# A change to a kernel

A Trainium2 kernel in raw Bass. Each change is traced through the code before it is run; then its result is given, and at the end why.

## The inputs

The reference program's inputs, by name, type and shape:

~~~text
x: float32 [2, 512, 128]
ctx_768: float32 [2, 32, 96]
mask_BxS_bf0: bool [2, 512]
mask_BxS2_bf0: bool [2, 32]
L0_xattn_ln1_w: float32 [128]
L0_xattn_ln1_b: float32 [128]
L0_xattn_qkv_w: float32 [128, 384]
L0_xattn_qkv_b: float32 [384]
L0_xattn_proj_w: float32 [128, 128]
L0_xattn_proj_b: float32 [128]
L0_xattn_ln2_w: float32 [128]
L0_xattn_ln2_b: float32 [128]
L0_xattn_q_w: float32 [128, 128]
L0_xattn_q_b: float32 [128]
L0_xattn_k_w: float32 [96, 128]
L0_xattn_k_b: float32 [128]
L0_xattn_v_w: float32 [96, 128]
L0_xattn_v_b: float32 [128]
L0_xattn_out_w: float32 [128, 128]
L0_xattn_out_b: float32 [128]
L0_xattn_ln3_w: float32 [128]
L0_xattn_ln3_b: float32 [128]
L0_xattn_mlp1_w: float32 [128, 512]
L0_xattn_mlp1_b: float32 [512]
L0_xattn_mlp2_w: float32 [512, 128]
L0_xattn_mlp2_b: float32 [128]
L1_xattn_Wq1: float32 [128, 1024]
L1_xattn_Wk1: float32 [128, 1024]
L1_xattn_Wv1: float32 [128, 1024]
L1_xattn_Wo1: float32 [1024, 128]
L1_xattn_bo1: float32 [128]
L1_xattn_Wq2: float32 [128, 1024]
L1_xattn_Wk2: float32 [96, 1024]
L1_xattn_Wv2: float32 [96, 1024]
L1_xattn_Wo2: float32 [1024, 128]
L1_xattn_bo2: float32 [128]
L1_xattn_Wp: float32 [128, 1024]
L1_xattn_bp: float32 [1024]
L1_xattn_W2: float32 [512, 128]
L1_xattn_b2: float32 [128]
L1_xattn_g1: float32 [128]
L1_xattn_be1: float32 [128]
L1_xattn_g2: float32 [128]
L1_xattn_be2: float32 [128]
L1_xattn_g3: float32 [128]
L1_xattn_be3: float32 [128]
L2_xattn_wq1: float32 [1024, 128]
L2_xattn_wk1: float32 [1024, 128]
L2_xattn_wv1: float32 [1024, 128]
L2_xattn_wo1: float32 [128, 1024]
L2_xattn_bo1: float32 [128]
L2_xattn_wq2: float32 [1024, 128]
L2_xattn_wk2: float32 [1024, 96]
L2_xattn_wv2: float32 [1024, 96]
L2_xattn_wo2: float32 [128, 1024]
L2_xattn_bo2: float32 [128]
L2_xattn_w_geglu: float32 [1024, 128]
L2_xattn_b_geglu: float32 [1024]
L2_xattn_w_ffout: float32 [128, 512]
L2_xattn_b_ffout: float32 [128]
L2_xattn_ln1_g: float32 [128]
L2_xattn_ln1_b: float32 [128]
L2_xattn_ln2_g: float32 [128]
L2_xattn_ln2_b: float32 [128]
L2_xattn_ln3_g: float32 [128]
L2_xattn_ln3_b: float32 [128]
L3_xattn_n1_w: float32 [128]
L3_xattn_n1_b: float32 [128]
L3_xattn_n2_w: float32 [128]
L3_xattn_n2_b: float32 [128]
L3_xattn_n3_w: float32 [128]
L3_xattn_n3_b: float32 [128]
L3_xattn_q1_w: float32 [128, 1024]
L3_xattn_k1_w: float32 [128, 1024]
L3_xattn_v1_w: float32 [128, 1024]
L3_xattn_o1_w: float32 [1024, 128]
L3_xattn_o1_b: float32 [128]
L3_xattn_q2_w: float32 [128, 1024]
L3_xattn_k2_w: float32 [96, 1024]
L3_xattn_v2_w: float32 [96, 1024]
L3_xattn_o2_w: float32 [1024, 128]
L3_xattn_o2_b: float32 [128]
L3_xattn_ff1_w: float32 [128, 1024]
L3_xattn_ff1_b: float32 [1024]
L3_xattn_ff2_w: float32 [512, 128]
L3_xattn_ff2_b: float32 [128]
~~~

## The kernel

This version passes the check below. Parts that the changes do not touch are left out, as marked.

~~~python
import concourse.bass as bass
from concourse import mybir
from contextlib import ExitStack
B, T, C = 2, 512, 128
NT = B * T // 128
TB = T // 128
S, CE = 32, 96
H = 16
D0 = C // H
D = 64
HID = 512
FC = HID // 128
G0 = 4
NG = H // G0
TURNS = H // 2
# ... lines 16 to 20 left out
        self.engine, self.semaphore, self.base, self.n = engine, semaphore, 0, 0
# ... lines 22 to 34 left out
def decoder_stack_kernel(nc, x_in, ctx_t, tgt_mask, enc_mask, consts, w0_qk, w0, wk0, vec0, rows0,
# ... lines 36 to 42 left out
    SCALE = float(D) ** -0.5
# ... lines 44 to 46 left out
    with ctx:
        def sb(name, shape, dt=f32):
            return ctx.enter_context(nc.sbuf_tensor(name, shape, dt))
        def sem(name):
            return ctx.enter_context(nc.semaphore(name))
# ... lines 52 to 70 left out
        wl0 = sb("wl0", [128, 4 * C + HID + FC * C])
        w0_v, w0_proj, w0_qT, w0_out = (wl0[:, n * C:(n + 1) * C] for n in range(4))
        w0_m1 = wl0[:, 4 * C:4 * C + HID]
        w0_m2 = wl0[:, 4 * C + HID:4 * C + 2 * HID].rearrange("p (j c) -> p j c", j=FC)
        wkv0 = sb("wkv0", [CE, 2 * C])
        v0 = sb("v0", [128, 13])
        r0 = sb("r0", [128, 4, C])
        wc = sb("wc", [CE, 2, H * D])
        wx = sb("wx", [128, H // 2, 2 * C])
        wf = sb("wf", [128, 2 * HID + FC * C])
        w_p, w_2 = wf[:, 0:2 * HID], wf[:, 2 * HID:].rearrange("p (j c) -> p j c", j=FC)
        vl = sb("vl", [128, 14])
        rl = sb("rl", [128, 3, C])
        Wh = sb("Wh", [128, 2, C], f32r)
        Wl = sb("Wl", [128, 2, C], f32r)
        QX = sb("QX", [128, 4, T], f32r)
        KX = sb("KX", [128, 4, T], f32r)
# ... lines 88 to 94 stand in the diff
        Gm = sb("Gm", [128, B, H * S])
        Um = sb("Um", [128, B, 4, C])
        cross_bias = sb("cross_bias", [1, B, H * S])
        em8 = sb("em8", [1, B, S], u8)
        em = sb("em", [1, B, S])
        keepn = sb("keepn", [1, B, S])
        poison = sb("poison", [1, 3 * B])
        cmax = sb("cmax", [128, 2, H])
        csum = sb("csum", [128, 2, H])
        crec = sb("crec", [128, 2, H])
        Ec = sb("Ec", [128, 2, H * S])
        Vaug = sb("Vaug", [128, NT, H, D0 + 1])
        Vg = sb("Vg", [128, 2, TB, G0, 32])
        OS = K2T[:, :, :].rearrange("p j k -> p (j k)")
        QH, KH, QX0 = QX[:, 0, :], QX[:, 1, :], QX[:, 2, :]
        KX0, QM = KX[:, 0:2, :], KX[:, 2:4, :]
        Qt = sb("Qt", [128, T])
        Kt = sb("Kt", [128, T])
        mcol0 = sb("mcol0", [128, TB, 128])
        room = sb("room", [128, 2 * G0 * TB * T])
        P0 = room[:, :].rearrange("p (u j k) -> p u j k", u=2, j=G0)
# ... lines 116 to 122 stand in the diff
        gl = room[:, 8192:8192 + 2 * T].rearrange("p (u t) -> p u t", u=2)
        P2T = room[:, 9216:9216 + 2 * 512].rearrange("p (u j t) -> p u j t", u=2, j=4)
        rden0 = sb("rden0", [128, 2, TB * G0])
        O0 = sb("O0", [128, NT, C])
        OT0 = room[:, 10240:10240 + NT * 128]
        tm8 = sb("tm8", [1, B, T], u8)
        eps = sb("eps", [128, NT])
        pool_pad, dve_pad = sb("pool_pad", [128, 1]), sb("dve_pad", [128, 1])
        tmr = sb("tmr", [1, B, T], bf16)
        onehot = sb("onehot", [1, 128], bf16)
        km8 = sb("km8", [128, NT], u8)
        keep = sb("keep", [128, NT])
        ps = ctx.enter_context(nc.psum_tensor("ps", [128, 8, 512], f32))
        consts_loaded, x_loaded, masks_loaded = sem("consts_loaded"), sem("x_loaded"), sem("masks_loaded")
        w0_loaded, wqk_loaded = sem("w0_loaded"), sem("wqk_loaded")
        wa_loaded = sem("wa_loaded")
        cross_loaded, ff_loaded, vec_loaded = sem("cross_loaded"), sem("ff_loaded"), sem("vec_loaded")
        zeroed, setup_done = sem("zeroed"), sem("setup_done")
        dve_step, pool_step, pad_written = sem("dve_step"), sem("pool_step"), sem("pad_written")
        ln_var, ln_rstd, ln_xhat = sem("ln_var"), sem("ln_rstd"), sem("ln_xhat")
        ln_turned, ln_hT, ln_hi, ln_lo = sem("ln_turned"), sem("ln_hT"), sem("ln_hi"), sem("ln_lo")
        bias_added = sem("bias_added")
        bf_done, masks_done = sem("bf_done"), sem("masks_done")
        v0_ready, v0_done = sem("v0_ready"), sem("v0_done")
        blocks_done, qb_ready, cross_bias_done = sem("blocks_done"), sem("qb_ready"), sem("cross_bias_done")
        q0_ready, q0_hi, q0_done = sem("q0_ready"), sem("q0_hi"), sem("q0_done")
        k0_ready, k0_hi, k0_done = sem("k0_ready"), sem("k0_hi"), sem("k0_done")
        d0_ready, d0_max = sem("d0_ready"), sem("d0_max")
        m0_ready, m0_done = sem("m0_ready"), sem("m0_done")
        s0_ready, s0_exp, s0_masked = sem("s0_ready"), sem("s0_exp"), sem("s0_masked")
        vg_done, o0_ready, o0_copied = sem("vg_done"), sem("o0_ready"), sem("o0_copied")
        o0_turned, o0_done = sem("o0_turned"), sem("o0_done")
        ot0_ready, ot0_done, proj_ready, proj_added = sem("ot0_ready"), sem("ot0_done"), sem("proj_ready"), sem("proj_added")
        w_hi, w_lo = sem("w_hi"), sem("w_lo")
        qk_ready, qk_hi, qk_lo = sem("qk_ready"), sem("qk_hi"), sem("qk_lo")
        v_ready, v_done = sem("v_ready"), sem("v_done")
# ... lines 159 to 164 stand in the diff
        c_ready, c_sub, c_exp, c_rec, c_norm = sem("c_ready"), sem("c_sub"), sem("c_exp"), sem("c_rec"), sem("c_norm")
        ct_ready, ct_done, co_ready, c_added = sem("ct_ready"), sem("ct_done"), sem("co_ready"), sem("c_added")
        f_ready, f_gelu, f_u = sem("f_ready"), sem("f_gelu"), sem("f_u")
        fo_ready, ff_added = sem("fo_ready"), sem("ff_added")
        stored = sem("stored")
        block = ctx.enter_context(nc.Block())
        ATTN, CROSS, FF = range(3)
        UNITS = H * B
        UNITS0 = NG * B
        LAST = TURNS - 1
        def half_nth(L, part, b):
            return (L * 3 + part) * B + b + 1
        def nth(l, i, k, per, e):
            return (l * UNITS + i * 4 + k) * per + e + 1
        def qk_nth(l, i, k, per=1, e=0):
            return nth(l, i, k, per, e) + 2 * per
        def couple_nth(l, i, b):
            return (l * TURNS + i) * B + b + 1
# ... lines 183 to 190 left out
        def cols_of(b):
            return slice(b * T, (b + 1) * T)
        @block.sync
        def _(sp):
# ... lines 195 to 201 left out
            def layer_loads(l, first):
                layer = bass.ds(l, 1)
                if not first:
# ... lines 205 to 209 left out
                if first:
# ... lines 211 to 215 left out
                if not first:
# ... lines 217 to 221 left out
            with sp.Fori(1, NG) as g:
                sp.wait_ge(k0_done, g * B)
                sp.dma_start(wqk[:, :], w0_qk[bass.ds(g, 1), :, :].rearrange("a p n -> (a p) n"))\
                  .then_inc(wqk_loaded, 16)
            layer_loads(0, True)
            with sp.Fori(1, LOOP_LAYERS) as l:
                layer_loads(l, False)
            for b in range(B):
                sp.wait_ge(ff_added, LOOP_LAYERS * B + b + 1)
                sp.dma_start(out_dram[:, rows_of(b), :], x[:, rows_of(b), :]).then_inc(stored, 16)
            sp.wait_ge(stored, 16 * B)
        @block.gpsimd
        def _(pool):
            steps = Steps(pool, pool_step)
            with nc.allow_non_contiguous_dma(reason="a mask of one byte per token, tokens onto partitions"):
                pool.dma_start(km8[:, :], tgt_mask.rearrange("b (t p) -> p (b t)", p=128)).then_inc(masks_loaded, 16)
            pool.dma_start(tm8[:, :, :], tgt_mask.rearrange("(a b) t -> a b t", a=1)).then_inc(masks_loaded, 16)
            pool.dma_start(em8[:, :, :], enc_mask.rearrange("(a b) s -> a b s", a=1)).then_inc(masks_loaded, 16)
            pool.memset(mhalf[:, :], -0.5).then_inc(zeroed, 1)
            pool.memset(eps[:, :], EPS).then_inc(zeroed, 1)
# ... lines 242 to 248 stand in the diff
            pool.memset(ones[:, :], 1.0).then_inc(setup_done, 1)
            pool.memset(ones_row[:, :], 1.0).then_inc(setup_done, 1)
            pool.memset(onehot[:, :].rearrange("p (j r) -> p j r", r=32)[:, :, ROW_MASK:ROW_MASK + 1], 1.0)\
                .then_inc(setup_done, 1)
            def inverse_std(L, part):
                for b in range(B):
                    pool.wait_ge(ln_var, half_nth(L, part, b))
                    steps.add(pool.tensor_tensor(veps[:, rows_of(b)], mv[:, rows_of(b), 1], eps[:, rows_of(b)],
                                                 ALU.add))
                    steps.wait()
                    pool.tensor_tensor(rstd[:, rows_of(b)], veps[:, rows_of(b)], mhalf[:, rows_of(b)], ALU.pow)\
                        .then_inc(ln_rstd, 1)
            def add_bias(L, part, row):
                for b in range(B):
                    pool.wait_ge(ln_xhat, half_nth(L, part, b))
                    pool.tensor_tensor(x[:, rows_of(b), :], x[:, rows_of(b), :],
                                       row.unsqueeze(1).to_broadcast([128, TB, C]), ALU.add).then_inc(bias_added, 1)
            def normalise_cross(L):
                for n in range(NT):
                    pool.wait_ge(c_rec, L * NT + n + 1)
                    p = Pc[:, n % 2, :].rearrange("p (h s) -> p h s", s=S)
                    pool.tensor_tensor(p, p, crec[:, n % 2, :].unsqueeze(2).to_broadcast([128, H, S]),
                                       ALU.mult).then_inc(c_norm, 1)
            def zero_diagonal(u, b):
                for t in range(TB):
# ... lines 274 to 277 left out
                    blk = P0[:, b, :, t * T + t * 128:t * T + (t + 1) * 128]
# ... lines 279 to 283 left out
            with pool.Fori(0, NG) as g:
# ... lines 285 to 291 left out
            with pool.Fori(0, LOOP_LAYERS) as l:
                kept = steps.enter(l, 3 * B + 2 * UNITS)
                for part in (ATTN, CROSS, FF):
# ... lines 295 to 298 left out
                    if part == ATTN:
                        with pool.Fori(0, TURNS) as i:
                            kept_i = steps.enter(i, 8)
                            for k in range(4):
                                pool.wait_ge(s_exp, nth(l, i, k, 2, 1))
                                steps.add(pool.tensor_tensor(Psum[:, k, :], Pt[:, k, 0, :], Pt[:, k, 1, :], ALU.add))
                                steps.wait()
                                steps.add(pool.tensor_tensor(Psum[:, k, :], Psum[:, k, :], Pt[:, k, 2, :], ALU.add))
                                steps.wait()
                                pool.tensor_tensor(Psum[:, k, :], Psum[:, k, :], Pt[:, k, 3, :], ALU.add)\
# ... lines 309 to 314 left out
        def _(act):
# ... lines 316 to 325 left out
            def turn_out(L, n):
# ... lines 327 to 329 left out
                act.activation(P2T[:, n % 2, :, :].rearrange("p j t -> p (j t)"), ps[:, 2 + n % 2, :],
                               ACT.Copy).then_inc(ct_done, 1)
# ... lines 332 to 346 left out
            for b in range(B):
                act.wait_ge(g_ready, b + 1)
                act.activation(Gm[:, b, :], ps[:, b, :], ACT.Copy).then_inc(g_done, 1)
            for b in range(B):
                act.wait_ge(u_ready, b + 1)
                act.activation(Um[:, b, :, :].rearrange("p j c -> p (j c)"), ps[:, 4 + b, :], ACT.Copy)\
# ... lines 353 to 359 left out
            def exps0(u, b, t):
                for j2 in range(2):
                    act.wait_ge(s0_ready, (u * TB + t) * 2 + j2 + 1)
                    act.activation(P0[:, b, 2 * j2:2 * j2 + 2, t * T + t * 128:(t + 1) * T],
                                   ps[:, 2 + 2 * j2:4 + 2 * j2, 0:T - t * 128], ACT.Exp, scale=SCALE0)\
                       .then_inc(s0_exp, 1)
            def sums_out(u):
                act.wait_ge(o0_ready, u + 1)
                act.activation(OS, ps[:, 7, :], ACT.Copy).then_inc(o0_copied, 1)
            def unit0_act(u, b, first=False, last=False):
# ... lines 370 to 376 left out
                if not first:
                    sums_out(u - 1)
            q_hi(0)
            k_hi(0)
            unit0_act(0, 0, first=True)
            unit0_act(1, 1)
            with act.Fori(1, NG - 1) as g:
# ... lines 384 to 387 left out
            sums_out(UNITS0 - 1)
            for b in range(B):
                act.wait_ge(ot0_ready, b + 1)
                act.activation(OT0[:, cols_of(b)], ps[:, b, :], ACT.Copy).then_inc(ot0_done, 1)
# ... lines 392 to 400 left out
            with act.Fori(0, LOOP_LAYERS) as l:
                for n, dst in enumerate((K2T, V2T)):
                    act.wait_ge(kv2_ready, 1 + l * 2 + n + 1)
                    act.activation(dst[:, :, :].rearrange("p j k -> p (j k)"), ps[:, n, :], ACT.Copy)\
                       .then_inc(kv2_done, 1)
                for r in range(2):
                    act.wait_ge(g_ready, B + l * 2 + r + 1)
                    for b in range(B):
                        src = ps[:, 2 + r, :].rearrange("p (j b s) -> p j b s", b=B, s=S)[:, :, b, :]
                        half = Gm[:, b, r * 256:(r + 1) * 256].rearrange("p (j s) -> p j s", s=S)
                        act.activation(half, src, ACT.Copy).then_inc(g_done, 1)
                for r in range(2):
                    act.wait_ge(u_ready, B + l * 2 + r + 1)
                    act.activation(Um[:, :, 2 * r:2 * r + 2, :],
                                   ps[:, 4 + r, :].rearrange("p (b j c) -> p b j c", b=B, j=2), ACT.Copy)\
                       .then_inc(u_done, 1)
                def weights_hi(i, n):
                    act.activation(Wh[:, n, :], of_pair(i, n), ACT.Copy).then_inc(w_hi, 1)
                def halves(e):
                    return slice(64 * e, 64 * e + 64), slice(64 - 64 * e, 128 - 64 * e)
                def q_hi_parts(i, k, slot):
                    act.wait_ge(qk_ready, qk_nth(l, i, k))
                    for e in range(2):
                        own = halves(e)[0]
                        act.activation(QX[own, slot + e, :], ps[own, 6, :], ACT.Copy)
                        act.activation(QB[own, slot + e, :], ps[own, 6, :], ACT.Copy).then_inc(qk_hi, 1)
                def k_hi_parts(i, k, slot):
                    act.wait_ge(qk_ready, qk_nth(l, i, k))
                    for e in range(2):
                        own, other = halves(e)
                        act.activation(KX[own, slot + e, :], ps[own, 6, :], ACT.Copy)
                        act.activation(KX[other, slot + e, :], ps[own, 6, :], ACT.Copy).then_inc(qk_hi, 1)
                def v_out(i, b):
                    act.wait_ge(v_ready, couple_nth(l, i, b))
                    act.activation(V[:, b, :, :].rearrange("p t c -> p (t c)"), ps[:, 6, :], ACT.Copy)\
                       .then_inc(v_done, 1)
                def exps(i, k, e):
# ... lines 438 to 445 stand in the diff
                    exps(i, k, 1)
                    if i is not LAST and k in (1, 2):
                        weights_hi(i + 1, k - 1)
                    if more and k % 2 == 1:
                        v_out(*((i, 1) if k == 1 else (i + 1, 0)))
                act.wait_ge(wa_loaded, l * 16 + 16)
                for n in range(2):
                    weights_hi(0, n)
                act.wait_ge(vec_loaded, l * 32 + 32)
                finish_ln(l + 1, ATTN, vl[:, 0:1], vl[:, 1:2], l)
# ... lines 456 to 466 stand in the diff
                for b in range(B):
                    for j in range(FC):
                        n = b * FC + j
                        act.wait_ge(f_ready, (l + 1) * B * FC + n + 1)
                        act.activation(gl[:, n % 2, :], ps[:, 2 * (n % 2), :], ACT.Gelu, bias=vl[:, 10 + j:11 + j])\
                           .then_inc(f_gelu, 1)
        @block.vector
        def _(dve):
            steps = Steps(dve, dve_step)
            def layer_norm(L, part, x_ready, x_nth, l=None):
                for b in range(B):
                    dve.wait_ge(x_ready, x_nth(b))
                    for n in range(b * TB, (b + 1) * TB):
                        ins = dve.bn_stats(stats[:, n, :], x[:, n, :])
                    steps.add(ins)
                    steps.wait()
                    dve.memset(dve_pad[:, :], 0.0)
# ... lines 484 to 486 left out
                for b in range(B):
                    dve.wait_ge(ln_rstd, half_nth(L, part, b))
                    for n in range(b * TB, (b + 1) * TB):
                        ins = dve.tensor_scalar(xhat[:, n, :], x[:, n, :], mv[:, n, 0:1], rstd[:, n:n + 1],
                                                ALU.subtract, ALU.mult)
# ... lines 492 to 498 left out
            def cross_dve(L):
# ... lines 500 to 509 left out
                def sums(n):
# ... lines 511 to 516 left out
                    dve.reciprocal(crec[:, n % 2, :], csum[:, n % 2, :]).then_inc(c_rec, 1)
# ... lines 518 to 520 left out
                    dve.tensor_tensor(x[:, n, :], ps[:, 4 + n % 2, 0:C], x[:, n, :], ALU.add).then_inc(c_added, 1)
                for n in range(NT):
                    softmax(n)
                    if n >= 1:
                        sums(n - 1)
                    if n >= 3:
                        add_out(n - 3)
                sums(NT - 1)
                for n in range(NT - 3, NT):
                    add_out(n)
            def ff_out(L):
                for b in range(B):
                    dve.wait_ge(bias_added, half_nth(L, FF, b))
                    dve.wait_ge(fo_ready, L * B + b + 1)
                    dve.tensor_tensor(x[:, rows_of(b), :], ps[:, 4 + b, :].rearrange("p (t c) -> p t c", c=C),
                                      x[:, rows_of(b), :], ALU.add).then_inc(ff_added, 1)
            dve.wait_ge(consts_loaded, 32)
# ... lines 538 to 543 stand in the diff
            steps.add(dve.tensor_scalar(em[:, :, :], em8[:, :, :], -BIG, None, ALU.mult))
            steps.add(dve.tensor_scalar(keepn[:, :, :], em8[:, :, :], -1.0, 1.0, ALU.mult, ALU.add))
            steps.wait()
            steps.add(dve.tensor_reduce(poison[:, 0:B], keepn[:, :, :], X, ALU.add))
            steps.wait()
            steps.add(dve.reciprocal(poison[:, B:2 * B], poison[:, 0:B]))
            steps.wait()
            steps.add(dve.tensor_scalar(poison[:, 2 * B:3 * B], poison[:, B:2 * B], 0.0, None, ALU.mult))
            dve.wait_ge(kv2_done, 2)
            for b in range(B):
                for src, dst in ((K2T, Ec), (V2T, Pc)):
                    ins = dve.tensor_tensor(dst[:, b, :].rearrange("p (h s) -> p h s", s=S),
                                            src[:, 0, b * S:(b + 1) * S].unsqueeze(1).to_broadcast([128, H, S]),
                                            head_mask.unsqueeze(2).to_broadcast([128, H, S]), ALU.mult)
                ins.then_inc(blocks_done, 1)
            dve.wait_ge(w0_loaded, 64)
            for b in range(B):
# ... lines 561 to 567 left out
                for t in range(TB):
                    n = b * TB + t
                    dve.tensor_scalar(Vaug[:, n, :, 0:D0], Vaug[:, n, :, 0:D0], keep[:, n:n + 1], None, ALU.mult)
# ... lines 571 to 580 left out
            def q_part(u):
                dve.wait_ge(q0_hi, u + 1)
                steps.add(dve.tensor_scalar(Qt[:, :], ps[:, 6, :], wqk[:, 256:257], tQ, ALU.add, ALU.mult))
                steps.wait()
                dve.scalar_tensor_tensor(out=QX0[:, :], in0=QH[:, :].bitcast(f32), scalar=sQ, in1=Qt[:, :],
                                         op0=ALU.mult, op1=ALU.add).then_inc(q0_done, 1)
            def k_part(u, parity):
                dve.wait_ge(k0_hi, u + 1)
                steps.add(dve.tensor_scalar(Kt[:, :], ps[:, 6, :], wqk[:, 257:258], tK, ALU.add, ALU.mult))
                steps.wait()
                dve.scalar_tensor_tensor(out=KX0[:, parity, :], in0=KH[:, :].bitcast(f32), scalar=sK, in1=Kt[:, :],
                                         op0=ALU.mult, op1=ALU.add).then_inc(k0_done, 1)
# ... lines 593 to 599 left out
            def outputs0(u, heads, cols, b):
# ... lines 601 to 603 left out
                steps.add(dve.reciprocal(r, o[:, :, :, D0]))
                steps.wait()
                for t in range(TB):
                    ins = dve.tensor_tensor(O0[:, b * TB + t, cols].rearrange("p (j d) -> p j d", d=D0),
                                            o[:, t, :, 0:D0], r[:, t, :].unsqueeze(2).to_broadcast([128, G0, D0]),
                                            ALU.mult)
# ... lines 610 to 615 left out
                for t in range(TB):
                    ins = dve.tensor_copy(Vg[:, b, t, :, 0:D0 + 1], Vaug[:, b * TB + t, heads_at(g), :])
                ins.then_inc(vg_done, 1)
            def heads_at(g):
                return bass.ds(g * G0, G0)
            def cols_at(g):
                return bass.ds(g * (G0 * D0), G0 * D0)
            def unit0(g, b, first=False, last=False, normalise=True):
                u = g * B + b
                dve.wait_ge(m0_ready, u + 1)
                dve.tensor_tensor(QM[:, b, :], ps[:, 6, :], QX0[:, :].bitcast(f32), ALU.add).then_inc(m0_done, 1)
                if normalise:
                    outputs0(u - 2, heads_at(g - 1), cols_at(g - 1), b)
                if not last:
                    dve.wait_ge(m0_done, u + 1)
                    q_part(u + 1)
                    k_part(u + 1, (b + 1) % 2)
# ... lines 633 to 639 stand in the diff
            maxima0(0)
            unit0(0, 0, first=True, normalise=False)
            unit0(0, 1, normalise=False)
            with dve.Fori(1, NG - 1) as g:
                kept = steps.enter(g - 1, 6)
                unit0(g, 0)
                unit0(g, 1)
                steps.leave(kept, NG - 2)
            unit0(NG - 1, 0)
            unit0(NG - 1, 1, last=True)
            for b in range(B):
                outputs0(UNITS0 - B + b, heads_at(NG - 1), cols_at(NG - 1), b)
            for b in range(B):
                dve.wait_ge(bias_added, half_nth(0, ATTN, b))
                dve.wait_ge(proj_ready, b + 1)
                dve.tensor_tensor(x[:, rows_of(b), :], ps[:, 2 + b, :].rearrange("p (t c) -> p t c", c=C),
                                  x[:, rows_of(b), :], ALU.add).then_inc(proj_added, 1)
# ... lines 657 to 660 left out
            with dve.Fori(0, LOOP_LAYERS) as l:
# ... lines 662 to 664 left out
                    dve.tensor_tensor(Wl[:, n, :], of_pair(i, n), Wh[:, n, :].bitcast(f32),
                                      ALU.subtract).then_inc(w_lo, 1)
                for n in range(2):
                    weights_lo(0, n)
                layer_norm(l + 1, ATTN, ff_added, lambda b: l * B + b + 1, l)
                def lo_parts(i, k, slot):
                    dve.wait_ge(qk_hi, qk_nth(l, i, k, 2, 1))
                    for e in range(2):
                        own, other = slice(64 * e, 64 * e + 64), slice(64 - 64 * e, 128 - 64 * e)
                        if k % 2 == 0:
                            ins = dve.tensor_tensor(QX[other, slot + e, :], ps[own, 6, :],
                                                    QX[own, slot + e, :].bitcast(f32), ALU.subtract)
                        else:
                            ins = dve.tensor_tensor(KB[own, slot + e, :], ps[own, 6, :],
                                                    KX[own, slot + e, :].bitcast(f32), ALU.subtract)
                    ins.then_inc(qk_lo, 1)
                def maximum(i, k, t):
# ... lines 682 to 692 stand in the diff
                                      x[:, rows_of(b), :], ALU.add).then_inc(o_done, 1)
                def unit(i, k, first=False, last=False):
                    e = k % 2
                    before = (i - 1, 1) if k == 1 else (i, 0) if k == 3 else None
                    if first and k == 1:
                        before = None
                    dve.wait_ge(m_ready, nth(l, i, k, 1, 0))
                    dve.tensor_tensor(QB[64 - 64 * e:64 - 64 * e + TB, k, :].rearrange("p (t q) -> p t q", t=TB),
                                      ps[0:TB, 4, 0:128].unsqueeze(1).to_broadcast([TB, TB, 128]),
# ... lines 702 to 718 stand in the diff
                lo_parts(0, -2, 0)
                lo_parts(0, -1, 0)
                for t in range(TB):
                    maximum(0, 0, t)
                for k in range(4):
                    unit(0, k, first=True)
                with dve.Fori(1, LAST) as i:
                    for k in range(4):
# ... lines 727 to 732 stand in the diff
                cross_dve(l + 1)
                layer_norm(l + 1, FF, c_added, lambda b: (l + 1) * NT + (b + 1) * TB)
                for b in range(B):
                    for j in range(FC):
                        n = b * FC + j
                        dve.wait_ge(f_gelu, (l + 1) * B * FC + n + 1)
                        dve.scalar_tensor_tensor(out=uT[:, b, j, :], in0=ps[:, 2 * (n % 2) + 1, :],
                                                 scalar=vl[:, 6 + j:7 + j], in1=gl[:, n % 2, :],
                                                 op0=ALU.add, op1=ALU.mult).then_inc(f_u, 1)
                ff_out(l + 1)
                steps.leave(kept_l, LOOP_LAYERS)
        @block.tensor
        def _(pe):
            def turn_ln(L, part):
                for b in range(B):
                    pe.wait_ge(ln_xhat, half_nth(L, part, b))
                    for t in range(TB):
# ... lines 750 to 849 left out
            def turned_scores(u, b, t, fresh):
                for j2 in range(2):
                    if not (fresh and t == 0):
                        pe.wait_ge(s0_exp, (u * TB + t) * 2 + j2 - 1)
                    for jj in range(2):
                        rows_j = slice(32 * (2 * j2 + jj), 32 * (2 * j2 + jj) + 32)
                        mm = pe.matmul(ps[:, 2 + 2 * j2 + jj, 0:T - t * 128], KX0[rows_j, b, t * 128:(t + 1) * 128],
                                       QM[rows_j, b, t * 128:T], start=True, stop=True)
                    mm.then_inc(s0_ready, 1)
            pieces0 = [(j, s) for j in range(G0) for s in range(TB)]
            def weighted0(b, pieces):
                for j, s in pieces:
                    mm = pe.matmul(ps[32 * j:32 * j + 32, 7, s * 128:T], Vg[:, b, s, j, :],
                                   P0[:, b, j, s * T + s * 128:(s + 1) * T], start=s == 0, stop=s == TB - 1)
# ... lines 864 to 869 left out
            def unit0(u, b, first=False, last=False, next_group=None, turns=True):
# ... lines 871 to 881 left out
                turned_scores(u, b, 0, first)
                if not last:
                    k_proj(u + 1, (b + 1) % 2)
                if not first:
                    pe.wait_ge(s0_masked, u * TB)
                    pe.wait_ge(vg_done, u)
                    if turns:
                        pe.wait_ge(o0_done, u - 1)
                for t in range(1, TB):
                    turned_scores(u, b, t, False)
                    if not first:
                        weighted0((b + 1) % 2, pieces0[t - 1:t])
                if not first:
                    weighted0((b + 1) % 2, pieces0[3:4])
                for e in range(TB * G0):
                    if not last:
                        row_max_scores(u + 1, (b + 1) % 2, e // G0, e % G0, False)
                    if not first and e < 12:
                        mm = weighted0((b + 1) % 2, pieces0[4 + e:5 + e])
                if not first:
# ... lines 902 to 908 stand in the diff
            pe.wait_ge(u_done, B)
            pe.wait_ge(wqk_loaded, 16)
            q_proj(0, 0)
            k_proj(0, 0)
            for e in range(TB * G0):
                row_max_scores(0, 0, e // G0, e % G0, e < 2)
            unit0(0, 0, first=True, turns=False)
            unit0(1, 1, next_group=1, turns=False)
            with pe.Fori(1, NG - 1) as g:
                unit0(g * B, 0)
                unit0(g * B + 1, 1, next_group=g + 1)
            unit0(UNITS0 - 2, 0)
            unit0(UNITS0 - 1, 1, last=True)
            turn_sums(UNITS0 - 2)
            pe.wait_ge(s0_masked, UNITS0 * TB)
            pe.wait_ge(vg_done, UNITS0)
            pe.wait_ge(o0_done, UNITS0 - 1)
# ... lines 926 to 943 left out
            with pe.Fori(0, LOOP_LAYERS) as l:
# ... lines 945 to 980 left out
                                       start=True, stop=True)
                    mm.then_inc(v_ready, 1)
                def row_max_scores(i, k, t, fresh=False):
                    if not fresh:
                        pe.wait_ge(d_max, nth(l, i, k, TB, t) - 2)
                    pe.matmul(ps[:, 4 + t % 2, :], QX[:, k % 4, t * 128:(t + 1) * 128], KX[:, k % 4, :],
                              start=True, stop=True).then_inc(d_ready, 1)
                def turned_scores(i, k, e, fresh):
                    if e == 0:
                        pe.wait_ge(m_done, nth(l, i, k, 1, 0))
                    if not fresh:
                        pe.wait_ge(s_exp, nth(l, i, k, 2, e) - 2)
                    for s in range(2 * e, 2 * e + 2):
                        keys = slice(s * 128, (s + 1) * 128)
                        pe.matmul(ps[:, s, :], KX[:, k, keys], QX[:, k, :], start=True, stop=False)
                        mm = pe.matmul(ps[:, s, :], KB[:, k, keys], QB[:, k, :], start=False, stop=True)
# ... lines 997 to 1010 stand in the diff
                        mm = pe.matmul(ps[:, 7, t * C:(t + 1) * C], On[:, t * 128:(t + 1) * 128], of_pair(i, 3),
                                       start=True, stop=True)
                    mm.then_inc(op_ready, 1)
                def unit(i, k, first=False, last=False):
                    b, e = k // 2, k % 2
                    before = (i, 0) if b == 1 else None if first else (i - 1, 1)
                    none_before = first and k == 0
                    more = not (i is LAST and k >= 2)
                    pe.wait_ge(d_max, nth(l, i, k, TB, TB - 1))
                    pe.transpose(ps[0:TB, 4, 0:128], mcol[:, 0:TB], ident).then_inc(m_ready, 1)
                    if e == 0:
                        if before:
                            pe.wait_ge(s_exp, nth(l, i, k - 1, 2, 1))
                            if not (first and b == 1):
# ... lines 1025 to 1061 stand in the diff
                pe.wait_ge(ln_lo, (l + 1) * B)
                project(0, -2)
                pe.wait_ge(qk_lo, qk_nth(l, 0, -2))
                project(0, -1)
                pe.wait_ge(qk_lo, qk_nth(l, 0, -1))
                values(0, 0)
                pe.wait_ge(u_done, B + (l + 1) * 2)
                for t in range(TB):
                    row_max_scores(0, 0, t, fresh=t < 2)
                for k in range(4):
                    unit(0, k, first=True)
                with pe.Fori(1, LAST) as i:
                    for k in range(4):
                        unit(i, k)
                for k in range(4):
                    unit(LAST, k, last=k == 3)
                pe.wait_ge(s_exp, nth(l, LAST, 3, 2, 1))
                pe.wait_ge(o_done, couple_nth(l, LAST, 0))
# ... lines 1080 to 1085 stand in the diff
                turn_ln(l + 1, FF)
                pe.wait_ge(ff_loaded, l * 16 + 16)
                ff_pe(l + 1, lambda n, j: [(2 * (n % 2), w_p[:, HID + j * 128:HID + (j + 1) * 128]),
                                           (2 * (n % 2) + 1, w_p[:, j * 128:(j + 1) * 128])], w_2,
                      lambda n: (f_u, l * B * FC + n + 1))
def kernel(**inputs):
    import numpy as _np
    import concourse.bacc as _bacc
    from concourse import mybir as _mybir
    from concourse.bass_utils import run_bass_kernel_spmd as _run
    a = {k: _np.asarray(v) for k, v in inputs.items()}
    f = a["x"].dtype
    l0 = {k[len("L0_xattn_"):]: v for k, v in a.items() if k.startswith("L0_")}
    consts = _np.zeros((128, 260 + H), f)
    consts[:, 0:128] = _np.eye(128)
    consts[:, 128:256] = _np.triu(_np.full((128, 128), -BIG), 1)
    row = _np.arange(128) % 32
# ... lines 1103 to 1121 left out
    w0 = _np.concatenate([l0["qkv_w"][:, 2 * C:], l0["proj_w"], l0["q_w"].T, l0["out_w"], l0["mlp1_w"],
# ... lines 1123 to 1128 left out
    def three(first, second, third, turned=True):
        second = a[n2 + second]
        return a[n1 + first], second.T if turned else second, a[n3 + third]
    def stack(*parts):
        return _np.stack([_np.concatenate(layer, axis=-1) for layer in zip(*parts)])
    def by_head(ws):
        return [w.T.reshape(H, D, C) for w in ws]
    def out_by_head(ws):
        return [w.reshape(H, D, C) for w in ws]
    def pair_cols(ws):
        return [w.reshape(C, H // 2, 2 * D).transpose(1, 0, 2) for w in ws]
    def pair_rows(ws):
        return [w.reshape(H // 2, 2 * D, C) for w in ws]
# ... lines 1142 to 1150 left out
    def col(ws):
        return [w.reshape(-1, 128).T for w in ws]
# ... lines 1153 to 1157 left out
    ctx_t = a["ctx_768"].reshape(B * S, CE).T
# ... lines 1159 to 1167 left out
    out = nc.dram_tensor("out", (B, T, C), _mybir.dt.float32, kind="ExternalOutput").ap()
# ... lines 1169 to 1171 left out
~~~

## The check

Each version is built for the chip and then run in the instruction-level simulator with its race detector on. The run must end, and the outputs must be finite and agree with the reference within bounds. A version can fail by a data race, a semaphore race, a deadlock, NaN or inf, wrong values, a read of memory that it has not written, or a refusal by the build. The simulator fills memory that was never written with NaN and refuses most reads of bytes that still belong to an earlier tile.

## Change 1, to the kernel above

~~~diff
--- before.py
+++ after.py
@@ -88,7 +88,8 @@
         KB = sb("KB", [128, 4, T], f32r)
         QB = sb("QB", [128, 4, T], f32r)
         V = sb("V", [128, B, TB, C])
-        ones = sb("ones", [128, D])
+        ones = sb("ones", [128, 32])
+        pick = sb("pick", [128, TB, D])
         mcol = sb("mcol", [128, TB])
         K2T = sb("K2T", [128, H // 2, B * S])
         V2T = sb("V2T", [128, H // 2, B * S])
@@ -116,7 +117,8 @@
         Pt = room[:, 0:4 * TB * T].rearrange("p (u k q) -> p u k q", u=4, k=TB)
         Psum = room[:, 8192:8192 + 4 * T].rearrange("p (u q) -> p u q", u=4)
         On = room[:, 10240:10240 + T]
-        Lr = room[:, 10240 + T:10240 + 2 * T]
+        Os = room[:, 10240 + T:10240 + 2 * T]
+        Lr = room[:, 10240 + 2 * T:10240 + 2 * T + 2 * 128]
         wa = room[:, 12288:12288 + TURNS * 4 * C].rearrange("p (i n) -> p i n", i=TURNS)
         Pc = room[:, 11264:11264 + 2 * H * S].rearrange("p (u n) -> p u n", u=2)
         uT = room[:, 4096:4096 + B * FC * T].rearrange("p (b j t) -> p b j t", b=B, j=FC)
@@ -159,6 +161,7 @@
         d_ready, d_max, m_ready, m_done = sem("d_ready"), sem("d_max"), sem("m_ready"), sem("m_done")
         s_ready, s_exp = sem("s_ready"), sem("s_exp")
         p_sum, l_ready, l_rec, o_norm = sem("p_sum"), sem("l_ready"), sem("l_rec"), sem("o_norm")
+        o_ready, o_copied, l_spread = sem("o_ready"), sem("o_copied"), sem("l_spread")
         op_ready, o_done = sem("op_ready"), sem("o_done")
         kv2_ready, kv2_done = sem("kv2_ready"), sem("kv2_done")
         g_ready, g_done, u_ready, u_done = sem("g_ready"), sem("g_done"), sem("u_ready"), sem("u_done")
@@ -242,7 +245,8 @@
             pool.memset(pool_pad[:, :], 0.0).then_inc(pad_written, 1)
             pool.memset(QB[:, :, :].bitcast(f32), 0.0).then_inc(zeroed, 1)
             pool.memset(onehot[:, :], 0.0).then_inc(zeroed, 1)
-            pool.wait_ge(zeroed, 4)
+            pool.memset(pick[:, :, :], 0.0).then_inc(zeroed, 1)
+            pool.wait_ge(zeroed, 5)
             pool.memset(mcol0[:, :, :], 0.0).then_inc(setup_done, 1)
             pool.memset(Vg[:, :, :, :, :], 0.0).then_inc(setup_done, 1)
             pool.memset(KB[:, :, :].bitcast(f32), 1.0).then_inc(setup_done, 1)
@@ -438,8 +442,15 @@
                     act.wait_ge(s_ready, nth(l, i, k, 2, e))
                     act.activation(Pt[:, k, 2 * e:2 * e + 2, :], ps[:, 2 * e:2 * e + 2, :], ACT.Exp,
                                    scale=SCALE).then_inc(s_exp, 1)
-                def unit(i, k):
+                def sums_out(i, b):
+                    act.wait_ge(o_ready, couple_nth(l, i, b))
+                    act.activation(Os, ps[:, 7, :], ACT.Copy).then_inc(o_copied, 1)
+                def unit(i, k, first=False):
                     more = not (i is LAST and k >= 2)
+                    if k == 3:
+                        sums_out(i, 0)
+                    if k == 1 and not first:
+                        sums_out(i - 1, 1)
                     if more:
                         (q_hi_parts, k_hi_parts)[k % 2](i, k, (k // 2 * 2 + 2) % 4)
                     exps(i, k, 0)
@@ -456,11 +467,14 @@
                 q_hi_parts(0, -2, 0)
                 k_hi_parts(0, -1, 0)
                 v_out(0, 0)
-                with act.Fori(0, LAST) as i:
+                for k in range(4):
+                    unit(0, k, first=True)
+                with act.Fori(1, LAST) as i:
                     for k in range(4):
                         unit(i, k)
                 for k in range(4):
                     unit(LAST, k)
+                sums_out(LAST, 1)
                 finish_ln(l + 1, CROSS, vl[:, 2:3], vl[:, 3:4])
                 cross_act(l + 1, SCALE)
                 finish_ln(l + 1, FF, vl[:, 4:5], vl[:, 5:6])
@@ -538,6 +552,9 @@
             dve.tensor_copy(ident_bf[:, :], ident).then_inc(bf_done, 1)
             dve.tensor_copy(tri_bf[:, :], tri).then_inc(bf_done, 1)
             layer_norm(0, ATTN, x_loaded, lambda b: 32)
+            dve.wait_ge(zeroed, 5)
+            for t in range(TB):
+                dve.memset(pick[32 * t:32 * t + 1, t, :], 1.0).then_inc(setup_done, 1)
             dve.wait_ge(masks_loaded, 48)
             dve.tensor_scalar(tmr[:, :, :], tm8[:, :, :], -BIG, None, ALU.mult).then_inc(masks_done, 1)
             steps.add(dve.tensor_scalar(keep[:, :], km8[:, :], -1.0, 1.0, ALU.mult, ALU.add))
@@ -633,7 +650,7 @@
                 values_of(u, g, b)
                 if not last:
                     maxima0(u + 1)
-            dve.wait_ge(setup_done, 6)
+            dve.wait_ge(setup_done, 10)
             dve.wait_ge(wqk_loaded, 16)
             q_part(0)
             k_part(0, 0)
@@ -682,11 +699,13 @@
                     dve.wait_ge(d_ready, nth(l, i, k, TB, t))
                     dve.tensor_reduce(mcol[:, t:t + 1], ps[:, 4 + t % 2, :], X, ALU.max, negate=True)\
                        .then_inc(d_max, 1)
+                def inverse_sums(i, b):
+                    dve.wait_ge(l_ready, couple_nth(l, i, b))
+                    dve.reciprocal(Lr, ps[:, 5, 0:2 * 128]).then_inc(l_rec, 1)
                 def normalise(i, b):
-                    dve.wait_ge(l_ready, couple_nth(l, i, b))
-                    dve.reciprocal(Lr, ps[:, 5, :]).then_inc(l_rec, 1)
-                    dve.wait_ge(l_rec, couple_nth(l, i, b))
-                    dve.tensor_tensor(On, ps[:, 7, :], Lr, ALU.mult).then_inc(o_norm, 1)
+                    dve.wait_ge(o_copied, couple_nth(l, i, b))
+                    dve.wait_ge(l_spread, couple_nth(l, i, b))
+                    dve.tensor_tensor(On, ps[:, 7, :], Os, ALU.mult).then_inc(o_norm, 1)
                 def add_output(i, b):
                     dve.wait_ge(op_ready, couple_nth(l, i, b))
                     dve.tensor_tensor(x[:, rows_of(b), :], ps[:, 7, :].rearrange("p (t c) -> p t c", c=C),
@@ -702,17 +721,18 @@
                                       ident[0:TB, 0:TB].unsqueeze(2).to_broadcast([TB, TB, 128]), ALU.mult)\
                        .then_inc(m_done, 1)
                     if before:
+                        inverse_sums(*before)
                         normalise(*before)
                     if not last:
                         maximum(i, k + 1, 0)
                         maximum(i, k + 1, 1)
                     if not (i is LAST and k >= 2):
                         lo_parts(i, k, (k // 2 * 2 + 2) % 4)
+                    if before:
+                        add_output(*before)
                     if not last:
                         maximum(i, k + 1, 2)
                         maximum(i, k + 1, 3)
-                    if before:
-                        add_output(*before)
                     if i is not LAST and k in (1, 2):
                         weights_lo(i + 1, k - 1)
                 dve.wait_ge(bias_added, half_nth(l + 1, ATTN, B - 1))
@@ -727,6 +747,7 @@
                         unit(i, k)
                 for k in range(4):
                     unit(LAST, k, last=k == 3)
+                inverse_sums(LAST, 1)
                 normalise(LAST, 1)
                 add_output(LAST, 1)
                 layer_norm(l + 1, CROSS, o_done, lambda b: couple_nth(l, LAST, b))
@@ -902,7 +923,7 @@
                     mm.then_inc(o0_ready, 1)
             pe.wait_ge(bf_done, 2)
             pe.wait_ge(masks_done, 1)
-            pe.wait_ge(setup_done, 6)
+            pe.wait_ge(setup_done, 10)
             pe.wait_ge(cross_bias_done, B)
             pe.wait_ge(g_done, B)
             pe.wait_ge(v0_done, B)
@@ -997,14 +1018,25 @@
                     mm.then_inc(s_ready, 1)
                 def weighted(b, s):
                     for e in range(2):
-                        pe.matmul(ps[64 * e:64 * e + 64, 7, :], V[:, b, s, 64 * e:64 * e + 64],
-                                  Pt[:, 2 * b + e, s, :], start=s == 0, stop=s == TB - 1)
+                        mm = pe.matmul(ps[64 * e:64 * e + 64, 7, :], V[:, b, s, 64 * e:64 * e + 64],
+                                       Pt[:, 2 * b + e, s, :], start=s == 0, stop=s == TB - 1)
+                    if s == TB - 1:
+                        mm.then_inc(o_ready, 1)
                 def denominators(i, b):
                     pe.wait_ge(p_sum, nth(l, i, 2 * b + 1, 1, 0))
                     for e in range(2):
-                        mm = pe.matmul(ps[64 * e:64 * e + 64, 5, :], ones[:, :], Psum[:, 2 * b + e, :], start=True,
-                                       stop=True)
+                        for t in range(TB):
+                            mm = pe.matmul(ps[32 * t:32 * t + 32, 5, e * 128:(e + 1) * 128], ones[:, :],
+                                           Psum[:, 2 * b + e, t * 128:(t + 1) * 128], start=True, stop=True)
                     mm.then_inc(l_ready, 1)
+                def spread_inverse(i, b):
+                    pe.wait_ge(l_rec, couple_nth(l, i, b))
+                    pe.wait_ge(o_copied, couple_nth(l, i, b))
+                    for t in range(TB):
+                        for e in range(2):
+                            mm = pe.matmul(ps[64 * e:64 * e + 64, 7, t * 128:(t + 1) * 128], pick[:, t, :],
+                                           Lr[:, e * 128:(e + 1) * 128], start=True, stop=True)
+                    mm.then_inc(l_spread, 1)
                 def out_rows(i, b):
                     pe.wait_ge(o_norm, couple_nth(l, i, b))
                     for t in range(TB):
@@ -1025,37 +1057,36 @@
                                 pe.wait_ge(o_done, couple_nth(l, *before) - 1)
                             weighted(before[1], 0)
                         pe.wait_ge(v_done, couple_nth(l, i, b))
+                    elif before:
+                        denominators(*before)
                     if more:
                         project(i, k)
-                    if before:
-                        if e == 0:
-                            weighted(before[1], 1)
-                        else:
-                            weighted(before[1], 3)
-                            denominators(*before)
+                    if before and e == 0:
+                        weighted(before[1], 1)
                     turned_scores(i, k, 0, none_before)
+                    if before and e == 1:
+                        spread_inverse(*before)
                     if not last:
                         if more and e == 1:
                             pe.wait_ge(qk_hi, qk_nth(l, i, k, 2, 0))
                         row_max_scores(i, k + 1, 0)
-                        if before and e == 1:
-                            pe.wait_ge(l_rec, couple_nth(l, *before))
                         row_max_scores(i, k + 1, 1)
                     turned_scores(i, k, 1, none_before)
+                    if before and e == 1:
+                        out_rows(*before)
                     if not last:
                         row_max_scores(i, k + 1, 2)
-                    if before:
-                        if e == 0:
-                            weighted(before[1], 2)
-                        else:
-                            out_rows(*before)
+                    if before and e == 0:
+                        weighted(before[1], 2)
                     if not last:
                         row_max_scores(i, k + 1, 3)
+                    if before and e == 0:
+                        weighted(before[1], 3)
                     if more:
                         pe.wait_ge(qk_lo, qk_nth(l, i, k))
                         if e == 1:
                             values(*((i, 1) if k == 1 else (i + 1, 0)))
-                pe.wait_ge(setup_done, 6)
+                pe.wait_ge(setup_done, 10)
                 pe.wait_ge(wa_loaded, l * 16 + 16)
                 turn_ln(l + 1, ATTN)
                 pe.wait_ge(ln_hT, half_nth(l + 1, ATTN, B - 1))
@@ -1080,6 +1111,7 @@
                 for s in range(TB):
                     weighted(1, s)
                 denominators(LAST, 1)
+                spread_inverse(LAST, 1)
                 out_rows(LAST, 1)
                 turn_ln(l + 1, CROSS)
                 cross_pe(l + 1, False)
~~~

### Trace

**1. Hunks in order.**
- `ones` shrinks from [128, 64] to [128, 32]. `pick` [128, 4, 64] is new.
- `Os` takes room 10752..11264. `Lr` moves to 11264..11520.
- `o_ready`, `o_copied` and `l_spread` are new.
- Pool zeroes `pick`; `zeroed` goes from 4 to 5.
- ACT gains `sums_out` (bank 7 to `Os`), and turn 0 is peeled from its loop.
- DVE writes `pick` rows 0, 32, 64 and 96; the `setup_done` waits go from 6 to 10.
- DVE splits `inverse_sums` (bank 5) from `normalise` (bank 7); `add_output` moves ahead of maxima 2 and 3.
- PE: `weighted` signals `o_ready`, `denominators` is packed into 256 columns of bank 5, `spread_inverse` is new, and the order in `unit` changes.
- The tail calls are extended on ACT, DVE and PE.

**2. Setup counts.** `zeroed` is raised by `mhalf`, `eps`, `QB`, `onehot` and `pick`, which makes 5. `setup_done` is raised by `mcol0`, `Vg`, `KB`, `ones`, `ones_row` and `onehot` on Pool, plus four DVE memsets: 10. A wait for 10 needs every increment, so no subset can satisfy it. The DVE memsets follow `dve.wait_ge(zeroed, 5)`, so the zeroing is complete before the ones land. PE reads `pick` only after its own wait for 10. Pool needs nothing from DVE before its memsets, so no cycle appears. Waits in the omitted lines cannot be judged.

**3. Is the packed arithmetic right?** `denominators` writes `ps[32 * t:32 * t + 32, 5, e * 128:(e + 1) * 128]` from `ones` (K=128, M=32) and 128 queries of `Psum`. For t=3, e=1 that is partitions 96..127, columns 128..255. All 128 partitions × 256 columns get written, so `dve.reciprocal(Lr, ps[:, 5, 0:2 * 128])` reads written data, shapes [128, 256] both. `pick[:, t, :]` is 1 only at partition 32t, so `spread_inverse` puts Lr[32t, e·128+q] into rows 64e..64e+63, column t·128+q. That is the inverse for head e and query t·128+q, matching the `weighted` layout. Each product is one term plus zeros times finite numbers.

**4. Start flags.** The e=1 matmul with `start=True` clears bits on columns that e=0 wrote in the same quadrant. The Trainium skill's PSUM page says such a start clears bits, not data, across the bank and written quadrants. Each of these outputs is a single matmul that never accumulates further, so its data stays. The `weighted` accumulations for e=0 and e=1 occupy different quadrants of bank 7. Between s=0 and s=3, the visible PE work goes to banks 0 to 5 (`project` is not printed; its readers use bank 6). No `spread_inverse` or `out_rows` falls inside an even unit, so the sums survive.

**5. Does `Lr` collide with `Pc`?** `Pc` is room 11264..12288, so `Lr` lies over its first 256 columns. That is a real overlap. Last use in a layer: DVE writes `Lr` in `inverse_sums(LAST, 1)`, PE reads it, then DVE waits `l_spread` in `normalise` and `op_ready` in `add_output` before `layer_norm(CROSS)` and `cross_dve`. Cross work is driven by DVE after that. In the other direction, `add_out` waits on cross outputs from PE for every n before `ff_out` and the next layer's `Lr` write. The body of `softmax` is omitted, but `c_added` closes the chain. `Os` overlaps `OT0`, whose PE reads precede `proj_ready`, which DVE consumes before the layer loop.

**6. Bank 5.** Take i=3, k=1, before=(2,1). PE first waits `d_max` for unit (3,1), t=3, so DVE has finished both odd maxima there. It transposes into bank 4, waits `p_sum` of (2,3), then writes bank 5. DVE reads it after `l_ready`. The removed `l_rec` wait before `row_max_scores(i, k + 1, 1)` reappears inside `spread_inverse`, which PE executes earlier in the same unit. Thus bank 5 is not rewritten under the reciprocal. In the tail, `denominators(LAST, 1)` follows the `d_max` wait of unit 3 and the `l_rec` wait for (LAST,0).

**7. Bank 7 and `Os`.** The chain per couple is:
- `weighted` s=0..3, then `o_ready`
- ACT copy, then `o_copied`
- PE spread after `l_rec` and `o_copied`, then `l_spread`
- DVE multiply, then `o_norm`
- `out_rows`, `op_ready`, addition, then `o_done`

The next `weighted(…, 0)` waits `o_done` of the preceding couple: at i=3, k=2, `couple_nth(l, 3, 0) - 1` is (2,1). The next ACT write to `Os` waits an `o_ready` behind that `o_done`, and hence follows the DVE read. The multiply has one PSUM input and one SBUF input, which the PSUM page permits.

**8. Counts on ACT.** Turn 0 calls `sums_out(0,0)` at k=3 and skips k=1. Turns 1..6 call (i-1,1) and (i,0). LAST calls (6,1), (7,0) and finally (7,1). That is 16 per layer, equal to `TURNS * B`, and in the order PE raises them. The peeled `i=0` still passes `i is not LAST` and runs `weights_hi(1, …)`.

**9. Could the new order deadlock?** Odd unit k=3: ACT waits `o_ready` of (i,0) first, and PE raised it at the end of k=2, before its `qk_lo` wait. ACT then serves `k_hi_parts`. PE waits `p_sum` of (i,1), which needs exponentials already issued. `turned_scores(…, 0)` needs `m_done`, which DVE raises before `inverse_sums`. PE's spread needs `l_rec`, whose `l_ready` PE has already issued. DVE then does maxima 0 and 1, `lo_parts`, and `add_output`, which waits `op_ready`. PE's `out_rows` stands before `row_max_scores(…, 2)`, and on the way PE needs only `qk_hi`, `s_exp` of the previous unit and `o_norm`. Moving `add_output` ahead of maximum 2 therefore matches PE order.

**10. Reuse of `V`, `Pt`, `Psum`.** `weighted(b, 3)` now runs earlier than before. `v_out(i+1, 0)` waits for `values` at the end of k=3, after `weighted(0, 3)` in k=2. `Psum` slots 2 and 3 are read in the next k=1, while Pool rewrites them after `s_exp` of the next k=2. `Pt` rewrites follow the PE `p_sum` waits through `s_ready`.

**11. Space and legality.** Net growth is 1024 - 128 = 896 bytes per partition, and hidden tensors prevent a total. Output starts of 0, 32, 64 and 96 are legal column tiles. Other uses of `ones`, if any, are unseen.

**12. Weighing.** No printed line yields a fault. The riskiest new access is `Lr` over `Pc`; it is closed by `dve.wait_ge(l_spread, couple_nth(l, i, b))` ahead of `cross_dve`. The next riskiest is bank 5, closed by the `l_rec` wait in `spread_inverse`. The forecast is a pass, with residual doubt over omitted waits and space.

Verdict before the run: it passes the check (chance of passing: 83 in 100).

### Result

The version passed the check.

## Why change 1 passed

A near version failed with a data race:

~~~text
RaceCondition: Serialization hazard (Pool instruction with Q7 core 2 writing SBUF partitions 32-47 then Pool instruction with Q7 core 0 writing SBUF partitions 32-47): the earlier instruction is Pool instruction #17 and engine Pool is only synchronized with Pool instructions through #13 when the current instruction issues; two Q7 cores both reading, or both writing, the same 16 SBUF partitions at the same time can corrupt data and hang the Pool engine (seen on trn2 hardware). Make the Pool engine wait for the earlier instruction's completion before it issues the current one.
Earlier instruction:
[cut]
~~~

From that version to this one:

~~~diff
--- before.py
+++ after.py
@@ -252,6 +252,4 @@
             pool.memset(KB[:, :, :].bitcast(f32), 1.0).then_inc(setup_done, 1)
             pool.memset(ones[:, :], 1.0).then_inc(setup_done, 1)
-            for t in range(TB):
-                pool.memset(pick[32 * t:32 * t + 1, t, :], 1.0).then_inc(setup_done, 1)
             pool.memset(ones_row[:, :], 1.0).then_inc(setup_done, 1)
             pool.memset(onehot[:, :].rearrange("p (j r) -> p j r", r=32)[:, :, ROW_MASK:ROW_MASK + 1], 1.0)\
@@ -555,4 +553,7 @@
             dve.tensor_copy(tri_bf[:, :], tri).then_inc(bf_done, 1)
             layer_norm(0, ATTN, x_loaded, lambda b: 32)
+            dve.wait_ge(zeroed, 5)
+            for t in range(TB):
+                dve.memset(pick[32 * t:32 * t + 1, t, :], 1.0).then_inc(setup_done, 1)
             dve.wait_ge(masks_loaded, 48)
             dve.tensor_scalar(tmr[:, :, :], tm8[:, :, :], -BIG, None, ALU.mult).then_inc(masks_done, 1)
~~~

The place most easily broken was setting the four ones in `pick`, whose rows start at partitions 0, 32, 64 and 96. In the near version Pool did this with `pool.memset(pick[32 * t:32 * t + 1, t, :], 1.0)`, directly after full-height memsets such as `ones`. Pool cores are counted from the operand's start partition, so at t=1 core 0 writes in partitions 32-47, which core 2 served in a full-height memset. Pool had been synchronised only through #13, and the earlier write was #17. The printed part of the message does not name the tensors. The pair is likely `ones` and the t=1 row of `pick`. The rule is the message's: two cores must not write the same 16 partitions at once, and this hazard is real on trn2. The GPSIMD page adds that consecutive Pool instructions are no barrier between cores.

Here the rows are written by `dve.memset(pick[32 * t:32 * t + 1, t, :], 1.0)`, so no Pool core is involved. `dve.wait_ge(zeroed, 5)` also puts Pool's zeroing of `pick` first, and `pe.wait_ge(setup_done, 10)` holds PE until all ten increments have come. The Pool memsets printed in that block all start at partition 0, so each core keeps its own partitions.

The trace in hindsight. Step 2 decided what could be decided: the zero-then-one order and the counts, five and ten, both recounted as right. It never asked why the ones are set by DVE rather than Pool, so the core hazard went unexamined, and step 12 ranked `Lr` over `Pc` highest.

Step 9 has one false claim: "PE needs only `qk_hi`, `s_exp` of the previous unit and `o_norm`". `row_max_scores` also waits on `d_max` (already reached by the unit's t=3 wait), and `spread_inverse` waits on `l_rec`, which the step itself names earlier, and on `o_copied`. The conclusion stands.

Steps 4, 5 and 9 lean on left-out bodies (`project`, `softmax`), and step 11 on a hidden space total. The pass settles these doubts for the simulator and the build.

To carry over. When a change adds Pool writes to a slice starting at a partition other than 0, count the Q7 cores from that start and check for a completion wait after any earlier Pool instruction in which another core wrote the same 16 partitions.
